# A change to a kernel

A Trainium2 kernel in raw Bass. Each change is traced through the code before it is run; then its result is given, and at the end why.

## The inputs

From the reference program:

~~~python
kernel_name = 'mk_adaln_attn_ffn_d1_seqx_r4_74dc9a'
~~~

The reference program's inputs, by name, type and shape:

~~~text
x: float32 [64, 64, 256]
itok_B_0_15: int32 [64]
itok_B_0_3: int32 [64]
L0_cond_weight: float32 [16, 256, 256]
L0_cond_bias: float32 [16, 256]
L0_attn_Wq: float32 [256, 256]
L0_attn_bq: float32 [256]
L0_attn_Aq: float32 [8, 256]
L0_attn_Bq: float32 [256, 8]
L0_attn_Wk: float32 [256, 256]
L0_attn_bk: float32 [256]
L0_attn_Ak: float32 [8, 256]
L0_attn_Bk: float32 [256, 8]
L0_attn_Wv: float32 [256, 256]
L0_attn_bv: float32 [256]
L0_attn_Av: float32 [8, 256]
L0_attn_Bv: float32 [256, 8]
L0_attn_Wo: float32 [256, 256]
L0_attn_bo: float32 [256]
L0_attn_Ao: float32 [8, 256]
L0_attn_Bo: float32 [256, 8]
L0_attn_rezero: float32 [1]
L0_cond2_lora_A: float32 [4, 16, 256]
L0_cond2_lora_B: float32 [4, 256, 16]
L0_cond2_lang_embed: float32 [4, 256]
L0_ffn_Ws1: float32 [256, 1024]
L0_ffn_bs1: float32 [1024]
L0_ffn_Ws2: float32 [512, 256]
L0_ffn_bs2: float32 [256]
L0_ffn_We1: float32 [12, 256, 1536]
L0_ffn_be1: float32 [12, 1536]
L0_ffn_We2: float32 [12, 768, 256]
L0_ffn_be2: float32 [12, 256]
L0_ffn_Wr: float32 [256, 12]
L0_ffn_br: float32 [12]
~~~

## The kernel

This version passes the check below. Parts that the changes do not touch are left out, as marked.

~~~python
import numpy as np
import concourse.bass as bass
from concourse import mybir
from contextlib import ExitStack
P = 128
B, S, D = 64, 64, 256
H, HD = 16, 16
NCAT, NLANG, RANK, LR = 16, 4, 16, 8
NE, HR, HS = 12, 768, 512
TAU = 1.5
TOK = B * S
NT = TOK // P
KC = D // P
U = 2 * P
# ... lines 15 to 21 stand in the diff
NJ, NJS = HR // 2 // P, HS // 2 // P
CW = 2 * P
UNITS = NE * NJ + NJS
# ... lines 25 to 35 stand in the diff
    f32, bf16, i32, u32 = mybir.dt.float32, mybir.dt.bfloat16, mybir.dt.int32, mybir.dt.uint32
    ALU, ACT, AX = mybir.AluOpType, mybir.ActivationFunctionType, mybir.AxisListType
    ds = bass.ds
    a = args
    out_rows = out
    ctx = ExitStack()
    with ctx:
        def sb(name, shape, dt=f32):
            return ctx.enter_context(nc.sbuf_tensor(name, shape, dt))
# ... lines 45 to 51 stand in the diff
            col[name] = consts[:, at:at + n]
            at += n
        ident = col["ident"]
        w1m = sb("w1_merged", [P, UNITS * CW])
        w1b = sb("w1_bias", [P, UNITS * P], bf16)
        langB = sb("lang_rows", [P, B], bf16)
        lrows = sb("token_rows", [P, NT, TWP])
        ltT = sb("token_rows_T", [P, TOK])
# ... lines 60 to 66 stand in the diff
        bs2_bc = sb("bs2_bc", [P, D])
        ws2 = sb("ws2", [P, HS // P, D])
        sh_x = sb("unit_rows_T", [P, 2, U])
        sh_lang = sb("unit_lang", [P, 2, U // S], bf16)
        arena = sb("arena", [P, SCRATCH + NT * D])
# ... lines 72 to 94 left out
        cond_w = [cut(2, KC, D) for _ in range(2)]
        cT = cut(KC, P)
        qT = cut(KC, P)
        kD = cut(KC, 2, P)
# ... lines 99 to 106 stand in the diff
        x2T = cut(KC, P)
        trow = cut(2, NLANG, RANK)
        lrow = cut(NLANG, NE)
        smax = cut(H)
        rsum = cut(H)
        wm = [cut(KC, D) for _ in range(4)]
# ... lines 113 to 126 left out
        lang_hot = cut(NT, NLANG)
        lang_tmp = cut(B)
        ali_f = cut(ALI)
        ali = cut(ALI // 2).bitcast(bf16)
        ba = sb("ba", [P, KC, NLR + 32])
# ... lines 132 to 140 stand in the diff
        r_n, r_tiles, r_end, r_base, r_one = [cut(NE) for _ in range(5)]
        r_et = cut(NS, NE)
        r_cmp = r_et.rearrange("p t e -> p (t e)")[:, 0:NE * NT].rearrange("p (e t) -> p e t", e=NE)
        r_ef = cut(NS)
        chosen = cut(NT * NE // 2).bitcast(bf16)
        zero_row = be2_bc[:, 0:TWP]
# ... lines 147 to 161 left out
        s_row = [cut(TWP) for _ in range(RING)]
# ... lines 163 to 166 left out
        w1x = [cut(NJ * CW) for _ in range(2)]
        w1bx = [cut(NJ * P // 2) for _ in range(2)]
        gated_be2 = [cut(D) for _ in range(2)]
        cut = Cut(stage)
# ... lines 171 to 177 stand in the diff
        d_be1, d_ws2 = sem("d_be1"), sem("d_ws2")
# ... lines 179 to 185 stand in the diff
         t_ps, t_sb, tT_ps, tT_sb, lg_sb, kept_t, kept_x2) = [sem(n) for n in (
             "c_ps c_ok cT_ps cT_sb xbo_sb xres_sb q_ps q_sb kv_ps k_sb v_sb s_ps max_sb shift_sb "
# ... lines 188 to 194 stand in the diff
        d_add = sem("d_add")
        w1x_ok, w1bx_ok, wide_ok = [sem(f"w1x_ok{j}") for j in range(NJ)], sem("w1bx_ok"), sem("wide_ok")
        (rowT_ps, rowT_sb, h_ps, g_ok, act_ok, gb_ok, y_ps, y_ok) = [sem(n) for n in (
            "rowT_ps", "rowT_sb", "h_ps", "g_ok", "act_ok", "gb_ok", "y_ps", "y_ok")]
        d_out_low, d_out_high, d_dummy = [sem(n) for n in ("d_out_low", "d_out_high", "d_dummy")]
        shx_ok, sh_ps, shg_ok, sha_ok, shy_ps, comb_ok = [sem(n) for n in (
            "shx_ok", "sh_ps", "shg_ok", "sha_ok", "shy_ps", "comb_ok")]
        first_loads = [
# ... lines 203 to 213 stand in the diff
        low_tiles = 2 * overlap[0]
        assert low_tiles * D >= NE * E2 - SCRATCH
        def copy_first(engine, copy, t, s, j):
            e = engine.value_load(expert_of[0:1, ds(t, 1)], min_val=0, max_val=NE - 1)
            copy(w1x[s % 2][:, j * CW:(j + 1) * CW], w1m[:, ds(e * (NJ * CW) + j * CW, CW)]).then_inc(w1x_ok[j], 1)
        n_merge = UNITS
        block = ctx.enter_context(nc.Block())
# ... lines 221 to 250 stand in the diff
            load_be1(0)
            load_tile(2, False)
            load_first(2, first_of(0, 2))
            load_tile(3, True)
            sp.dma_start(ws2[:, :, :].rearrange("p k n -> p (k n)"), a["ws2"]).then_inc(d_ws2, 16)
            for i in range(1, 3):
                load_tile(i + 3, i == 2)
                sp.wait_ge(merge_ps, i)
                load_first(i - 1, first_of(0, i - 1))
            def two_steps(e, more):
                i = 2 * e + 3
                load_tile(i + 3, False)
                sp.wait_ge(l_sum, e + 1)
                load_be1(e + 1)
                if more:
                    for j in (0, 1):
                        sp.wait_ge(merge_ps, 3 * e + (j + 3))
                        load_first(j, first_of(e + 1, j))
                load_tile(i + 4, True)
                if more:
                    sp.wait_ge(merge_ps, 3 * e + 5)
# ... lines 272 to 277 left out
            sp.wait_ge(lg_sb, NT)
            sp.wait_ge(kept_t, NT)
            sp.wait_ge(kept_x2, NT)
            sp.wait_ge(tT_sb, NT)
            def store_out(n, d_out):
                sp.wait_ge(comb_ok, n + 1)
                sp.dma_start(out_rows[ds(n * P, P), :], x2res[:, ds(n * D, D)]).then_inc(d_out, 16)
            def load_second(e):
                sp.dma_start(arena[:, ds(e * E2, E2)], a["we2"][ds(e, 1), :, :].rearrange("o p n -> (o p) n")
                             ).then_inc(d_w2, 16)
# ... lines 288 to 291 left out
            sp.wait_ge(d_out_low, 16 * low_tiles)
            for e in overlap:
                load_second(e)
            with sp.Fori(overlap[0], NT // 2 - 2) as u:
                for v in range(2):
                    store_out(2 * u + v, d_out_high)
            sp.wait_ge(r_done, 1)
            sp.dma_start(be2_bc[:, :], a["L0_ffn_be2"].rearrange("e n -> (e n)").partition_broadcast(P)
# ... lines 300 to 323 stand in the diff
                pool.wait_ge(d_x[s], turn(i, odd))
                if not (isinstance(i, int) and i < 2):
                    pool.wait_ge(x2_sb, i - 1)
                nc.gpsimd.tensor_tensor(x_res[s], x_in[s][:, 0:D], bo_rz, ALU.add).then_inc(xbo_sb, 1)
            def residual_c(i, odd):
                s = int(odd)
                pool.wait_ge(c_ok, i + 1)
                pool.wait_ge(xbo_sb, i + 1)
                nc.gpsimd.tensor_tensor(x_res[s], x_res[s], c_sb, ALU.add).then_inc(xres_sb, 1)
            def keep(i, odd):
                pool.wait_ge(x2_sb, i + 1)
                nc.gpsimd.tensor_tensor(x2res[:, ds(i * D, D)], x2[int(odd)], bs2_bc[:, :], ALU.add).then_inc(kept_x2, 1)
# ... lines 336 to 338 left out
            def cut_bias(g, units, dst):
# ... lines 340 to 342 left out
                nc.gpsimd.tensor_tensor(l_ps[:, 0:n], l_ps[:, 0:n], l_be1[:, 0:n], ALU.add).then_inc(l_sum, 1)
                pool.wait_ge(l_sum, g + 1)
                nc.gpsimd.tensor_tensor(l_high[:, 0:n], l_ps[:, 0:n], col["past_high"].to_broadcast([P, n]),
                                        ALU.mult).then_inc(l_cut, 1)
                pool.wait_ge(l_cut, 4 * g + 1)
                nc.gpsimd.tensor_tensor(l_rest[:, 0:n], l_ps[:, 0:n], l_high[:, 0:n], ALU.subtract).then_inc(l_cut, 1)
                pool.wait_ge(l_cut, 4 * g + 2)
                nc.gpsimd.tensor_tensor(l_mid[:, 0:n], l_rest[:, 0:n], col["past_mid"].to_broadcast([P, n]),
                                        ALU.mult).then_inc(l_cut, 1)
# ... lines 352 to 381 stand in the diff
            with pool.Fori(0, NE) as e:
                tile_steps(2 * e + 3, True)
                tile_steps(2 * e + 4, False)
                cut_bias(e + 1, NJ, w1b[:, ds(e * (NJ * P), NJ * P)])
            for i in range(2 * NE + 3, NT):
# ... lines 387 to 416 stand in the diff
            for t in range(2):
                copy_last(t)
            pool.wait_ge(d_out_low, 16 * low_tiles)
            pool.wait_ge(d_out_high, 16 * (NT - low_tiles))
            for t in range(NS):
                if t + 2 < NS:
                    pool.wait_ge(h_ps, 2 * t + 2)
# ... lines 424 to 434 stand in the diff
                act.wait_ge(merge_ps, n + 1)
                if cut_before is not None:
                    act.wait_ge(l_cut, cut_before)
                copy(w1m[:, ds(at_col, CW)], ps[:, 6, 0:CW])
                copy(l_ps[:, j * P:(j + 1) * P], ps[:, 6, CW:CW + P]).then_inc(merge_sb, 1)
            act.wait_ge(s_sp1, 1)
            copy(wr[0:NLR + NLANG, :], ps[0:NLR + NLANG, 6, 0:NE]).then_inc(s_sp1c, 1)
# ... lines 442 to 451 left out
            def exps(i):
                act.wait_ge(shift_sb, i + 1)
                nc.scalar.activation(probs, probs, ACT.Exp).then_inc(prob_sb, 1)
            def pT_copy(i):
                act.wait_ge(pT_ps, 2 * i + 1)
                copy(probsT[:, 0:4, :].rearrange("p a n -> p (a n)"), ps[:, 0, :]).then_inc(pTa_sb, 1)
# ... lines 458 to 463 left out
            def tT_copy(i):
                act.wait_ge(tT_ps, i + 1)
                copy(ltT[:, ds(i * P, P)], ps[:, 7, 0:P]).then_inc(tT_sb, 1)
# ... lines 467 to 498 left out
            def unit_copy(u, half):
                copy(sh_x[:, half, :], ltT[:, ds(u * U, U)])
                copy(sh_lang[:, half, :], langB[:, ds(u * (U // S), U // S)]).then_inc(shx_ok, 1)
# ... lines 502 to 522 left out
            def widen(t, s, arrived):
                act.wait_ge(d_row[s], arrived)
# ... lines 525 to 528 left out
                copy(s_wide[s % 2][:, P:2 * P].rearrange("p (d n) -> p d n", n=BW),
                     s_row[s][:, NLR:TWP].unsqueeze(1).to_broadcast([P, P // BW, BW])).then_inc(wide_ok, 1)
# ... lines 531 to 543 left out
            act.wait_ge(sh_ps, 2 * (TOK // U))
# ... lines 545 to 553 left out
        def _(dve):
            links = [0]
            def link(ins):
                links[0] += 1
                ins.then_inc(chain, 1)
                dve.wait_ge(chain, links[0])
            V = nc.vector
            dve.wait_ge(d_first, ALL_FIRST)
            V.tensor_copy(ali, ali_f).then_inc(s_const, 1)
            V.tensor_copy(tri_b[:, :], col["tri"]).then_inc(s_const, 1)
            V.tensor_copy(lang_tmp, lang_b[:, :])
            link(V.tensor_copy(lang_f, lang_i[:, :]))
            V.tensor_scalar(langB[:, :], lang_tmp, col["lang_row"], col["one_row"], ALU.is_equal, ALU.add)
            for lang in range(NLANG):
                V.tensor_scalar(lang_hot[:, :, lang], lang_f, float(lang), None, ALU.is_equal)
            dve.wait_ge(s_zero, 3)
            for s in range(2):
                for h in range(2):
                    V.tensor_copy(vD[s][:, :, :, 32 + h],
                                  col["kv"][:, h:h + 1].unsqueeze(2).to_broadcast([P, 2, 8]))
# ... lines 574 to 582 stand in the diff
                if n < 3:
                    ins.then_inc(s_mrgc, 1)
                else:
                    link(ins)
                    V.tensor_scalar(flat, flat, rz, None, ALU.mult).then_inc(s_mrgc, 1)
            def c_add(i, odd):
                s = int(odd)
                dve.wait_ge(c_ps, i + 1)
                dve.wait_ge(d_cb[s], 2 * turn(i, odd))
                if not isinstance(i, int) or i > 0:
                    dve.wait_ge(xres_sb, i)
                V.tensor_tensor(c_sb, ps[:, 5, 0:D], cond_bias[s], ALU.add).then_inc(c_ok, 1)
# ... lines 595 to 612 left out
            def shift(i):
                dve.wait_ge(s_ps, i + 1)
                V.tensor_reduce(smax.rearrange("p (g h) -> p g h", g=4), scores, AX.X, ALU.max).then_inc(max_sb, 1)
# ... lines 616 to 618 left out
                V.tensor_tensor(probs.rearrange("p (g h k) -> p g h k", g=4, k=S), scores,
                                smax.rearrange("p (g h) -> p g h", g=4).unsqueeze(3).to_broadcast([P, 4, 4, S]),
                                ALU.subtract).then_inc(shift_sb, 1)
            def pT_copy(i):
                dve.wait_ge(pT_ps, 2 * i + 2)
                V.tensor_copy(probsT[:, 4:8, :].rearrange("p a n -> p (a n)"), ps[:, 1, :]).then_inc(pTv_sb, 1)
            o_acc = ps[:, 2, 0:8 * 34].rearrange("p (a n) -> p a n", n=34)
            def normalize(i):
# ... lines 627 to 629 left out
                V.tensor_tensor(onorm.rearrange("p (a h d) -> p a h d", h=2, d=HD),
                                o_acc[:, :, 0:32].rearrange("p a (h d) -> p a h d", h=2),
                                rsum.rearrange("p (a h) -> p a h", h=2).unsqueeze(3).to_broadcast([P, 8, 2, HD]),
                                ALU.mult).then_inc(o_sb, 1)
            def x2_add(i, odd):
# ... lines 635 to 639 left out
                V.tensor_tensor(x2[s], ps[:, 7, 0:D], x_res[s], ALU.add).then_inc(x2_sb, 1)
            def lang_routers():
                dve.wait_ge(s_sp1c, 1)
                V.tensor_tensor(r_lang[0:TW, :].rearrange("p (l n) -> p l n", l=NLANG),
                                wr[0:TW, :].unsqueeze(1).to_broadcast([TW, NLANG, NE]),
                                col["block"][0:TW, :].rearrange("p (l n) -> p l n", l=NLANG),
                                ALU.mult).then_inc(r_lang_ok, 1)
            def router_consts():
# ... lines 648 to 651 left out
                V.tensor_scalar(e_bc.rearrange("p l n -> p (l n)"),
                                ps[:, 6, KC * NLANG * NE:(KC + 1) * NLANG * NE], 1.0 / TAU, None,
                                ALU.mult).then_inc(ar_sb, 1)
# ... lines 655 to 660 left out
            def t_mask(i):
# ... lines 662 to 668 left out
                V.tensor_tensor(trow, t_all[:, :, 0:RANK].unsqueeze(1).to_broadcast([P, 2, NLANG, RANK]),
                                hot.unsqueeze(1).unsqueeze(3).to_broadcast([P, 2, NLANG, RANK]), ALU.mult).then_inc(t_sb, 1)
            def logit_sum(i):
                dve.wait_ge(t_sb, i + 1)
                V.tensor_reduce(logits[:, ds(i, 1), :].rearrange("p o n -> p (o n)"),
                                lrow.rearrange("p l n -> p n l"), AX.X, ALU.add).then_inc(lg_sb, 1)
            def tile_steps(i, odd, first=False):
# ... lines 676 to 683 left out
                if not first:
                    t_mask(i - 1)
                normalize(i)
                if two_more:
                    c_add(i + 2, odd)
# ... lines 689 to 697 stand in the diff
            tile_steps(0, False, first=True)
            router_consts()
            tile_steps(1, True)
# ... lines 701 to 719 left out
            def chosen_experts():
                V.tensor_tensor(chosen.rearrange("p (t e) -> p t e", e=NE), r_m1, r_m2, ALU.add).then_inc(r_chosen, 1)
                V.tensor_tensor(r_d, r_max2, r_max1, ALU.subtract).then_inc(r_gap, 1)
            def expert_bases():
# ... lines 724 to 729 left out
                link(V.tensor_tensor_scan(r_end, r_one, r_tiles, 0.0, ALU.mult, ALU.add))
                link(V.tensor_tensor(r_base, r_end, r_tiles, ALU.subtract))
            def slot_bases():
                link(V.scalar_tensor_tensor(out=r_a, in0=r_base.unsqueeze(1).to_broadcast([P, NT, NE]),
                                            scalar=float(P), in1=ps[:, 6, 0:NT * NE].rearrange("p (t e) -> p t e", e=NE),
# ... lines 735 to 743 stand in the diff
                link(V.reciprocal(gate[:, 0, :], r_s))
                V.tensor_tensor(gate[:, 1, :], gate[:, 0, :], r_d, ALU.mult).then_inc(r_gates, 1)
            def tile_experts():
                link(V.tensor_tensor(r_et, r_base.unsqueeze(1).to_broadcast([P, NS, NE]),
                                     col["slot_tile"].unsqueeze(2).to_broadcast([P, NS, NE]), ALU.is_le))
                link(V.tensor_reduce(r_ef, r_et, AX.X, ALU.add))
                V.tensor_scalar(expert_of[:, :], r_ef[0:1, :], -1.0, None, ALU.add).then_inc(r_done, 1)
            def sh_multiply(u, half):
                for hf in range(2):
                    dve.wait_ge(shg_ok, 2 * u + (hf + 1))
                    V.tensor_tensor(sh_aT[half][:, 2 * hf:2 * hf + 2, :].rearrange("p k n -> p (k n)"), ps[:, hf, :],
                                    sh_g[hf], ALU.mult).then_inc(sha_ok, 1)
            def combine(u, v, half):
                n = 2 * u + v
                dve.wait_ge(shy_ps, n + 1)
                V.tensor_tensor(x2res[:, ds(n * D, D)], x2res[:, ds(n * D, D)], ps[:, 4 + v, half * D:(half + 1) * D],
                                ALU.add).then_inc(comb_ok, 1)
# ... lines 761 to 766 left out
            dve.wait_ge(d_zero, 16)
# ... lines 768 to 777 left out
            sh_multiply(2, 0)
            expert_bases()
            slot_bases()
            for v in range(2):
# ... lines 782 to 811 stand in the diff
                V.tensor_copy(s_rowT[s % 2], ps[:, 7, 0:P])
                V.tensor_copy(s_langT[s % 2], ps[:, 7, P:2 * P]).then_inc(rowT_sb, 1)
            def multiply(t, s, hf):
                dve.wait_ge(g_ok, 2 * t + (hf + 1))
                V.tensor_tensor(actT_sb[s % 2][:, hf, :], ps[:, hf, 0:HH], g_sb[hf], ALU.mult).then_inc(act_ok, 1)
            def gate_bias(t, s):
# ... lines 818 to 820 left out
                V.tensor_scalar(gated_be2[s % 2], be2_bc[:, ds(e * D, D)], s_row[s][:, W_COL:W_COL + 1], None,
                                ALU.mult).then_inc(gb_ok, 1)
            def add_bias(t, s):
                dve.wait_ge(y_ps, t + 1)
                dve.wait_ge(gb_ok, t + 1)
                if not (isinstance(t, int) and t < YR):
                    dve.wait_ge(d_add, 16 * t - 16 * (YR - 1))
                V.scalar_tensor_tensor(out=y_sb[s % YR], in0=ps[:, 4 + s % 2, 0:D],
                                       scalar=s_row[s][:, W_COL:W_COL + 1], in1=gated_be2[s % 2],
                                       op0=ALU.mult, op1=ALU.add).then_inc(y_ok, 1)
# ... lines 831 to 843 left out
            dve.wait_ge(sh_ps, 2 * (TOK // U))
# ... lines 845 to 847 left out
            dve.wait_ge(d_be2, 16)
            routed_tiles(0, first=True)
            with dve.Fori(1, NS // RING) as q:
                routed_tiles(q)
            routed_tiles(NS // RING, last=True)
            add_bias(NS - 1, (NS - 1) % RING)
# ... lines 854 to 871 stand in the diff
                for c in range(KC):
                    mm(ps[:, 6, c * n:(c + 1) * n], a_rows[:, c * P:(c + 1) * P], r_lang[0:NLR, :], start=True, stop=True)
                mm(ps[:, 6, KC * n:(KC + 1) * n], ones_f[NLR:TW, :], r_lang[NLR:TW, :], start=True,
                   stop=True).then_inc(ar_ps, 1)
            def condition(i, odd):
                s = int(odd)
                pe.wait_ge(d_x[s], turn(i, odd))
                pe.wait_ge(d_cw[s], 2 * turn(i, odd))
                if not isinstance(i, int) or i > 0:
                    pe.wait_ge(q_sb, i)
                for b in range(2):
                    for k in range(KC):
                        last = mm(ps[b * S:(b + 1) * S, 5, 0:D], xT[s][:, k, b * S:(b + 1) * S],
                                  cond_w[s][:, b, k, :], start=(k == 0), stop=(k == KC - 1))
                last.then_inc(c_ps, 1)
            def c_transpose(i):
                pe.wait_ge(c_ok, i + 1)
# ... lines 889 to 896 stand in the diff
                def transposed(w, bank, at):
                    for m in range(KC):
                        for k in range(KC):
                            last = mm(ps[:, bank, at + m * P:at + (m + 1) * P], wm[w][:, k, m * P:(m + 1) * P], cT[:, k, :],
# ... lines 901 to 906 stand in the diff
                        for k in range(KC):
                            last = mm(ps[h * S:(h + 1) * S, 4, D + b * P:D + (b + 1) * P].rearrange(
# ... lines 909 to 914 stand in the diff
                pe.wait_ge(k_sb, i + 1)
                if not isinstance(i, int) or i > 0:
                    pe.wait_ge(pTa_sb, i)
# ... lines 918 to 987 left out
            def tile_steps(i, odd, first=False, merge_a=None, merge_b=None):
# ... lines 989 to 1005 left out
                if not first:
                    low_rank(i - 1)
                attend(i, odd)
                if not first:
# ... lines 1010 to 1023 stand in the diff
            tile_steps(1, True, merge_b=(0, 0, 16))
            tile_steps(2, False, merge_b=(1, 1, 16))
            with pe.Fori(0, NE) as e:
# ... lines 1027 to 1069 left out
            def ranks():
# ... lines 1071 to 1076 left out
                mm(ps[:, 7, 0:n], ones_b[:, :], chosen, start=True, stop=True).then_inc(r_rank, 1)
            def shared_next(u, half):
                for hf in range(2):
                    hidden(u + 1, 1 - half, hf)
                shared_out(u, half)
            pe.wait_ge(tT_sb, NT)
            pe.wait_ge(d_ws2, 16)
            shared_out(0, 0)
            for hf in range(2):
# ... lines 1086 to 1094 stand in the diff
                pe.wait_ge(wide_ok, t + 1)
                if not isinstance(t, int) or t > 0:
                    pe.wait_ge(rowT_sb, t)
                tr(ps[:, 7, 0:P], s_wide[s % 2][:, 0:P], ident)
                tr(ps[:, 7, P:2 * P], s_wide[s % 2][:, P:2 * P], ident).then_inc(rowT_ps, 1)
            def first_layer(t, s):
# ... lines 1101 to 1104 left out
                for j in range(NJ):
                    at = slice(j * P, (j + 1) * P)
# ... lines 1107 to 1138 left out
            pe.wait_ge(d_w2, 16 * NE)
# ... lines 1140 to 1148 left out
def shape_constants():
    c = np.zeros((P, sum(CONST_COLS.values())), np.float32)
    at, p = 0, np.arange(P)
    cols = {
# ... lines 1153 to 1157 left out
        "slot_tile": np.broadcast_to(np.arange(NS), (P, NS)),
        "block": np.repeat(np.where(p[:, None] < NLR, p[:, None] // RANK == np.arange(NLANG), np.where(
            p[:, None] < NLR + NLANG, p[:, None] - NLR == np.arange(NLANG), p[:, None] == TW - 1)), NE, axis=1),
        "past_high": p[:, None] % 32 // BW >= 1,
# ... lines 1162 to 1167 stand in the diff
        at += n
    ali = np.zeros((P, ALI), np.float32)
    for g in range(4):
        slopes = np.array([0.5 ** (m * 8 + g * 2 + h) for m in range(2) for h in range(2)])
# ... lines 1172 to 1176 left out
def layouts(inputs):
# ... lines 1178 to 1183 left out
    at = {}
    pos = 0
    for name, n in SMALL_COLS.items():
        at[name] = slice(pos, pos + n)
# ... lines 1188 to 1205 left out
    return {
        "x_both": np.concatenate([x, xT], axis=2), "small": small,
        "itok_B_0_15": g["itok_B_0_15"],
        "lang_of": np.repeat(g["itok_B_0_3"].reshape(NT, 2).T, S, axis=0),
# ... lines 1210 to 1217 stand in the diff
        "bo_rows": np.broadcast_to(g["L0_attn_bo"], (P, D)), "bs2_rows": np.broadcast_to(g["L0_ffn_bs2"], (P, D)),
        "be1_rows": be1.reshape(NE + 1, P, NJ * P), "we1": we1, "ws1": ws1,
        "we2": g["L0_ffn_We2"].reshape(NE, HR // P, P, D).transpose(0, 2, 1, 3).reshape(NE, P, -1),
        "ws2": g["L0_ffn_Ws2"].reshape(HS // P, P, D).transpose(1, 0, 2).reshape(P, -1),
# ... lines 1222 to 1239 left out
~~~

## The check

Each version is built for the chip and then run in the instruction-level simulator with its race detector on. The run must end, and the outputs must be finite and agree with the reference within bounds. A version can fail by a data race, a semaphore race, a deadlock, NaN or inf, wrong values, a read of memory that it has not written, or a refusal by the build. The simulator fills memory that was never written with NaN and refuses most reads of bytes that still belong to an earlier tile. The race detector takes semaphore waits and drains, with what follows from them, as order. Queue order serves between TensorE's matmuls and transposes, except in the row-tile case below; on another engine it does not order a compute instruction's write after an earlier compute instruction's read, whatever the distance. It also counts as data races, when nothing orders them, two engines on one PSUM bank and 32-partition quadrant, reads included; two matmuls from different row tiles of one tiling mode into one bank and quadrant; and two Pool instructions in which different Q7 cores both read or both write the same 16 partitions, the cores being counted from each operand's start partition. A wait on an engine's compute instruction covers its earlier compute instructions. Most reads of SBUF or PSUM bytes last written under another tensor's name are refused, padding included.

## Change 1, to the kernel above

~~~diff
--- before.py
+++ after.py
@@ -15,7 +15,7 @@
 NLR = NLANG * RANK
 TW = NLR + NLANG + 1
 TWP = 72
-W_COL, ID_COL = TW, TW + 1
+W_COL = TW
 BW = TWP - NLR
 RN = RANK + NE
 NS = (2 * TOK + NE * (P - 1)) // P
@@ -25,11 +25,15 @@
 HH = NJ * P
 E2 = HR // P * D
 SCRATCH = 14240
+PAIRS, TB = 2 * NT, 4
+BATCHES = PAIRS // TB
+PAD_ROW = 2 * TOK
 RING = 6
 YR = 3
 NEG = -3.0e38
 CONST_COLS = dict(ident=P, tri=P, kmask=2, kv=2, count_down=NE, tile_start=NT, slot_tile=NS,
-                  block=NLANG * NE, past_high=1, past_mid=1, lang_row=1, one_row=1)
+                  block=NLANG * NE, past_high=1, past_mid=1, lang_row=1, one_row=1,
+                  in_tile=P, part_back=1, pad_row=1, id_high=2 * PAIRS)
 SMALL_COLS = dict(wr_raw=KC * NE, bq=KC, bk=KC, rz=1, wr=NE)
 ALI = P + 4 * S
 def adaln_attn_moe(nc, args, out):
@@ -45,7 +49,7 @@
         def sem(name):
             return ctx.enter_context(nc.semaphore(name))
         x2_dram = nc.dram_tensor("x2_dram", [TOK, D], f32).ap()
-        slot_rows = nc.dram_tensor("slot_rows", [NS * P, TWP], f32).ap()
+        gated_rows = nc.dram_tensor("gated_rows", [PAD_ROW + P, TWP], f32).ap()
         consts = sb("consts", [P, sum(CONST_COLS.values())])
         col, at = {}, 0
         for name, n in CONST_COLS.items():
@@ -60,7 +64,15 @@
         logits = sb("logits", [P, NT, NE])
         lgc = sb("logit_consts", [P, NT, NE])
         gate = sb("gate", [P, 2, NT])
-        slot = sb("slot", [P, 2, NT], u32)
+        slot_f = sb("slot", [P, 2, NT])
+        slot_i = sb("slot_int", [P, PAIRS], i32)
+        slot_tile = sb("slot_tile_of", [P, PAIRS])
+        slot_pos = sb("slot_position", [P, PAIRS])
+        hot_tile = sb("hot_tile", [P, TB, NS])
+        hot_pos = [sb(f"hot_position{b}", [P, TB, P], bf16) for b in range(2)]
+        hot_id = [sb(f"hot_id{b}", [P, TB, 2, NS], bf16) for b in range(2)]
+        from_row = sb("from_row", [P, NS], u32)
+        to_row = sb("to_row", [P, NS], u32)
         expert_of = sb("expert_of", [1, NS], i32)
         be2_bc = sb("be2_bc", [P, NE * D])
         stage = sb("stage", [P, NJ * 1024])
@@ -99,8 +111,7 @@
         vD = [cut(2, 8, 34) for _ in range(2)]
         probs = cut(1024)
         probsT = cut(8, P)
-        low_a = probs[0:LR, :].rearrange("p (n d) -> p n d", n=4)
-        low_b = probsT[0:LR, :, :].rearrange("p a n -> p (a n)").rearrange("p (n d) -> p n d", n=4)
+        low = probs[:, 0:2 * D]
         onorm = cut(D)
         oT = cut(KC, P)
         x2 = [cut(D) for _ in range(2)]
@@ -132,9 +143,9 @@
         cat_i = sb("cat_i", [1, B], i32)
         lang_i = sb("lang_i", [P, NT], i32)
         lang_b = sb("lang_b", [P, B], i32)
-        tok_id = sb("tok_id", [P, NT + 1], i32)
         tri_b = sb("tri_b", [P, P], bf16)
         ones_b = sb("ones_b", [P, P], bf16)
+        id_parts = col["id_high"].rearrange("p (n v) -> p n v", v=2)
         cut = Cut(be2_bc)
         r_a, r_b, r_m1, r_m2 = [cut(NT, NE) for _ in range(4)]
         r_max1, r_max2, r_s, r_d = [cut(NT) for _ in range(4)]
@@ -171,7 +182,9 @@
         sh_g = [cut(2 * U) for _ in range(2)]
         sh_aT = [cut(HS // P, U) for _ in range(2)]
         ps = ctx.enter_context(nc.psum_tensor("ps", [P, 8, 512], f32))
-        d_cat, d_first, d_wT, d_zero = [sem(n) for n in ("d_cat", "d_first", "d_wT", "d_zero")]
+        d_cat, d_first, d_low, d_bs2, d_zero = [sem(n) for n in ("d_cat", "d_first", "d_low", "d_bs2", "d_zero")]
+        d_wT = [sem(f"d_wT{c}") for c in "qkvo"]
+        s_ones = sem("s_ones")
         d_x = [sem(f"d_x{s}") for s in range(2)]
         d_cw = [sem(f"d_cw{s}") for s in range(2)]
         d_cb = [sem(f"d_cb{s}") for s in range(2)]
@@ -179,7 +192,7 @@
         s_const, s_hot, s_sp1, s_sp1c, s_mrg, s_mrgc, r_lang_ok, ar_ps, ar_sb = [sem(n) for n in (
             "s_const", "s_hot", "s_sp1", "s_sp1c", "s_mrg", "s_mrgc", "r_lang_ok", "ar_ps", "ar_sb")]
         l_sum, l_cut = sem("l_sum"), sem("l_cut")
-        s_zero, s_id, s_pad = sem("s_zero"), sem("s_id"), sem("s_pad")
+        s_zero, s_row_rest, s_pad = sem("s_zero"), sem("s_row_rest"), sem("s_pad")
         chain = sem("chain")
         (c_ps, c_ok, cT_ps, cT_sb, xbo_sb, xres_sb, q_ps, q_sb, kv_ps, k_sb, v_sb, s_ps, max_sb, shift_sb,
          prob_sb, pT_ps, pTa_sb, pTv_sb, o_ps, rsum_sb, o_sb, oT_ps, oT_sb, att_ps, x2_sb, x2T_ps, x2T_sb,
@@ -188,7 +201,8 @@
              "prob_sb pT_ps pTa_sb pTv_sb o_ps rsum_sb o_sb oT_ps oT_sb att_ps x2_sb x2T_ps x2T_sb "
              "t_ps t_sb tT_ps tT_sb lg_sb kept_t kept_x2").split()]
         d_stage = [sem(f"d_stage{j}") for j in range(NJ)]
-        d_w2, d_be2, d_scatter, gate_col = sem("d_w2"), sem("d_be2"), sem("d_scatter"), sem("gate_col")
+        d_w2, d_be2, d_gated, gate_col = sem("d_w2"), sem("d_be2"), sem("d_gated"), sem("gate_col")
+        tile_hot, ids_hot, ids_ps, ids_sb = sem("tile_hot"), sem("ids_hot"), sem("ids_ps"), sem("ids_sb")
         merge_ps, merge_sb, r_gap, r_exp, r_chosen, r_rank, r_slots, r_gates, r_done = [sem(n) for n in (
             "merge_ps", "merge_sb", "r_gap", "r_exp", "r_chosen", "r_rank", "r_slots", "r_gates", "r_done")]
         d_row = [sem(f"d_row{s}") for s in range(RING)]
@@ -203,11 +217,8 @@
             (consts[:, :], a["consts"]), (small, a["small"]), (ali_f, a["alibi"]),
             (aT.rearrange("p c l n -> p (c l n)"), a["lora_aT"]), (a_rows, a["lora_a"]), (ba[:, :, :].rearrange("p c n -> p (c n)"), a["lora_ba"]),
             (lang_i[:, :], a["lang_of"]), (lang_b[:, :], a["lang_rows"]), (bv_half, a["bv_half"]), (bo_bc, a["bo_rows"])]
-        weight_loads = [
-            (low_a.rearrange("r n d -> r (n d)"), a["low_a"]), (low_b.rearrange("r n d -> r (n d)"), a["low_b"]),
-            (bs2_bc[:, :], a["bs2_rows"])]
-        weight_loads += [(wm[n].rearrange("p c n -> p (c n)"), a["wT"][n]) for n in range(4)]
-        ALL_FIRST, ALL_WEIGHTS = 16 * len(first_loads), 16 * len(weight_loads)
+        ALL_FIRST = 16 * len(first_loads)
+        PROJECTIONS = (1, 2, 0, 3)
         def turn(i, odd):
             return 8 * i + (8 if odd else 16)
         overlap = [e for e in range(NE) if (e + 1) * E2 > SCRATCH]
@@ -221,30 +232,35 @@
         @block.sync
         def _(sp):
             sp.dma_start(cat_i[:, :], a["itok_B_0_15"].unsqueeze(0)).then_inc(d_cat, 16)
-            for dst, src in weight_loads[0:2]:
-                sp.dma_start(dst, src).then_inc(d_wT, 16)
             def load_first(j, src):
                 sp.dma_start(stage_w[j].rearrange("p c r n -> p (c r n)"), src).then_inc(d_stage[j], 16)
             def first_of(e, j):
                 return a["we1"][ds(e, 1), j, :, :].rearrange("o p n -> (o p) n")
-            sp.wait_ge(d_cat, 16)
-            def load_tile(i, odd):
-                s = int(odd)
-                if not (isinstance(i, int) and i < 2):
-                    sp.wait_ge(xbo_sb, i - 1)
-                    sp.wait_ge(c_ok, i - 1)
+            def load_x(i, s):
                 sp.dma_start(x_in[s], a["x_both"][ds(i, 1), :, :].rearrange("o p n -> (o p) n")).then_inc(d_x[s], 16)
+            def load_condition(i, s):
                 for b in range(2):
                     cat = sp.value_load(cat_i[0:1, ds(i * 2 + b, 1)], min_val=0, max_val=NCAT - 1)
                     sp.dma_start(cond_w[s][:, b].rearrange("p c n -> p (c n)"), a["cond_w"][ds(cat, 1), :, :].rearrange(
                         "o p n -> (o p) n")).then_inc(d_cw[s], 16)
                     sp.dma_start(cond_bias[s][b * S:(b + 1) * S, :], a["L0_cond_bias"][ds(cat, 1), :].rearrange(
                         "o n -> (o n)").partition_broadcast(S)).then_inc(d_cb[s], 16)
+            def load_tile(i, odd):
+                if not (isinstance(i, int) and i < 2):
+                    sp.wait_ge(xbo_sb, i - 1)
+                    sp.wait_ge(c_ok, i - 1)
+                load_x(i, int(odd))
+                load_condition(i, int(odd))
             def load_be1(g):
                 sp.dma_start(l_be1, a["be1_rows"][ds(g, 1), :, :].rearrange("o p n -> (o p) n")).then_inc(d_be1, 16)
-            load_tile(0, False)
-            for dst, src in weight_loads[2:]:
-                sp.dma_start(dst, src).then_inc(d_wT, 16)
+            load_x(0, 0)
+            for n in PROJECTIONS[0:2]:
+                sp.dma_start(wm[n].rearrange("p c n -> p (c n)"), a["wT"][n]).then_inc(d_wT[n], 16)
+            sp.wait_ge(d_cat, 16)
+            load_condition(0, 0)
+            for n in PROJECTIONS[2:]:
+                sp.dma_start(wm[n].rearrange("p c n -> p (c n)"), a["wT"][n]).then_inc(d_wT[n], 16)
+            sp.dma_start(bs2_bc[:, :], a["bs2_rows"]).then_inc(d_bs2, 16)
             load_tile(1, True)
             for j in range(NJS):
                 load_first(j, a["ws1"][j])
@@ -300,24 +316,12 @@
                          ).then_inc(d_be2, 16)
             for n in range(NT - 4, NT):
                 store_out(n, d_out_high)
-            def load_rows(t, s):
-                if not (isinstance(t, int) and t < RING):
-                    sp.wait_ge(d_add, 16 * t - 16 * (RING - 1))
-                sp.dma_start(s_row[s], slot_rows[ds(t * P, P), :]).then_inc(d_row[s], 16)
-            sp.wait_ge(d_scatter, 16 * 2 * NT)
-            for s in range(RING):
-                load_rows(s, s)
-            with sp.Fori(1, NS // RING) as q:
-                for s in range(RING):
-                    load_rows(RING * q + s, s)
-            for s in range(NS % RING):
-                load_rows(NS - NS % RING + s, s)
         @block.gpsimd
         def _(pool):
+            nc.gpsimd.memset(ones_b[:, :], 1.0).then_inc(s_ones, 1)
             nc.gpsimd.memset(lrows[:, :, :], 0.0).then_inc(s_zero, 1)
             for s in range(2):
                 nc.gpsimd.memset(vD[s], 0.0).then_inc(s_zero, 1)
-            nc.gpsimd.memset(ones_b[:, :], 1.0).then_inc(s_zero, 1)
             nc.gpsimd.memset(ones_f, 1.0).then_inc(s_zero, 1)
             def residual(i, odd):
                 s = int(odd)
@@ -352,30 +356,23 @@
                 pool.wait_ge(l_cut, 4 * g + 3)
                 nc.gpsimd.tensor_tensor(dst, l_rest[:, 0:n], l_mid[:, 0:n], ALU.subtract).then_inc(l_cut, 1)
             nc.gpsimd.memset(be2_bc[:, 0:TWP + D], 0.0).then_inc(s_pad, 1)
-            nc.gpsimd.iota(tok_id[:, :], pattern=[[P, NT + 1]], base=0, channel_multiplier=1).then_inc(s_id, 1)
             pool.wait_ge(s_zero, 1)
-            pool.wait_ge(s_id, 1)
-            pool.wait_ge(s_pad, 1)
-            nc.gpsimd.tensor_copy(zero_row[:, ID_COL:ID_COL + 1].bitcast(i32), tok_id[:, NT:NT + 1]).then_inc(s_pad, 1)
-            nc.gpsimd.tensor_copy(lrows[:, :, ID_COL:ID_COL + 1].rearrange("p t o -> p (t o)").bitcast(i32),
-                                  tok_id[:, 0:NT]).then_inc(s_id, 1)
-            nc.gpsimd.memset(lrows[:, :, TW - 1:TW], 1.0).then_inc(s_id, 1)
+            nc.gpsimd.memset(lrows[:, :, TW - 1:TW], 1.0).then_inc(s_row_rest, 1)
             pool.wait_ge(s_hot, 1)
-            nc.gpsimd.tensor_copy(lrows[:, :, NLR:NLR + NLANG], lang_hot).then_inc(s_id, 1)
+            nc.gpsimd.tensor_copy(lrows[:, :, NLR:NLR + NLANG], lang_hot).then_inc(s_row_rest, 1)
             residual(0, False)
             residual(1, True)
             residual_c(0, False)
             residual_c(1, True)
-            pool.wait_ge(s_pad, 2)
-            pool.dma_start(slot_rows.rearrange("(t p) n -> p t n", p=P),
-                           zero_row.unsqueeze(1).to_broadcast([P, NS, TWP])).then_inc(d_zero, 16)
+            pool.wait_ge(s_pad, 1)
+            pool.dma_start(gated_rows[PAD_ROW:PAD_ROW + P, :], zero_row).then_inc(d_zero, 16)
             pool.dma_start(out_rows[TOK:TOK + P, :], zero_out).then_inc(d_dummy, 16)
             def tile_steps(i, odd, last=False):
                 if not last:
                     residual(i + 1, not odd)
                     residual_c(i + 1, not odd)
                 keep(i - 1, not odd)
-            pool.wait_ge(d_wT, ALL_WEIGHTS)
+            pool.wait_ge(d_bs2, 16)
             tile_steps(1, True)
             tile_steps(2, False)
             cut_bias(0, NJS, w1b[:, NE * NJ * P:])
@@ -387,30 +384,34 @@
                 tile_steps(i, i % 2 == 1, last=(i == NT - 1))
             keep(NT - 1, True)
             pool.wait_ge(kept_t, NT)
-            pool.wait_ge(s_id, 4)
-            pool.wait_ge(d_zero, 16)
+            pool.wait_ge(s_row_rest, 2)
             pool.wait_ge(r_gates, 1)
             for k in range(2):
-                pool.wait_ge(r_slots, k + 1)
                 nc.gpsimd.tensor_copy(lrows[:, :, W_COL:W_COL + 1].rearrange("p t o -> p (t o)"),
                                       gate[:, k, :]).then_inc(gate_col, 1)
                 pool.wait_ge(gate_col, k + 1)
-                for i in range(NT):
-                    pool.indirect_dma_start(slot_rows, bass.IndirectOffsetOnAxis(slot[:, k, i:i + 1], 0),
-                                            lrows[:, i, :], None).then_inc(d_scatter, 16)
-                pool.wait_ge(d_scatter, 16 * NT * (k + 1))
+                pool.dma_start(gated_rows[k * TOK:(k + 1) * TOK, :].rearrange("(t p) n -> p t n", p=P),
+                               lrows[:, :, :]).then_inc(d_gated, 16)
+                pool.wait_ge(d_gated, 16 * k + 16)
+            def load_rows(t, s):
+                pool.indirect_dma_start(s_row[s], None, gated_rows,
+                                        bass.IndirectOffsetOnAxis(from_row[:, t:t + 1], 0)).then_inc(d_row[s], 16)
             def add_rows(t, s):
                 pool.wait_ge(y_ok, t + 1)
                 if t > 0:
                     pool.wait_ge(d_add, 16 * t)
                 pool.wait_ge(d_dummy, 16)
                 pool.indirect_dma_start(out_rows,
-                                        bass.IndirectOffsetOnAxis(s_row[s][:, ID_COL:ID_COL + 1].bitcast(u32), 0),
+                                        bass.IndirectOffsetOnAxis(to_row[:, t:t + 1], 0),
                                         y_sb[t % YR], None, compute_op=ALU.add).then_inc(d_add, 16)
             def copy_last(t):
                 copy_first(pool, nc.gpsimd.tensor_copy, t, t, 2)
                 e = pool.value_load(expert_of[0:1, ds(t, 1)], min_val=0, max_val=NE - 1)
                 nc.gpsimd.tensor_copy(w1bx[t % 2].bitcast(bf16), w1b[:, ds(e * (NJ * P), NJ * P)]).then_inc(w1bx_ok, 1)
+            pool.wait_ge(d_zero, 16)
+            pool.wait_ge(ids_sb, 2)
+            for s in range(RING):
+                load_rows(s, s)
             pool.wait_ge(r_done, 1)
             pool.wait_ge(sh_ps, 2 * (TOK // U))
             pool.wait_ge(l_cut, 4 * (NE + 1))
@@ -424,11 +425,15 @@
                     copy_last(t + 2)
                 if t > 0:
                     add_rows(t - 1, (t - 1) % RING)
+                    if t - 1 + RING < NS:
+                        load_rows(t - 1 + RING, (t - 1) % RING)
             add_rows(NS - 1, (NS - 1) % RING)
             pool.wait_ge(d_add, 16 * NS)
         @block.scalar
         def _(act):
             copy = nc.scalar.copy
+            for n in range(4):
+                act.dma_start(low[32 * n:32 * n + LR, :], a["low"][n]).then_inc(d_low, 16)
             for dst, src in first_loads:
                 act.dma_start(dst, src).then_inc(d_first, 16)
             def merge_copy(n, j, at_col, cut_before=None):
@@ -574,9 +579,9 @@
             V.tensor_scalar(bq_quarter, bq_col, 0.25, None, ALU.mult)
             V.tensor_scalar(bo_rz, bo_bc, rz, None, ALU.mult).then_inc(s_hot, 1)
             dve.wait_ge(s_hot, 1)
-            def low_rank_weight(n):
-                dve.wait_ge(s_mrg, n + 1)
-                dve.wait_ge(d_wT, ALL_WEIGHTS)
+            def low_rank_weight(at, n):
+                dve.wait_ge(s_mrg, at + 1)
+                dve.wait_ge(d_wT[n], 16)
                 flat = wm[n].rearrange("p c n -> p (c n)")
                 ins = V.scalar_tensor_tensor(out=flat, in0=ps[:, n, :], scalar=1.0 / LR, in1=flat,
                                              op0=ALU.mult, op1=ALU.add)
@@ -689,9 +694,9 @@
                 if not first:
                     logit_sum(i - 1)
             c_add(0, False)
+            for at, n in enumerate(PROJECTIONS):
+                low_rank_weight(at, n)
             lang_routers()
-            for n in range(4):
-                low_rank_weight(n)
             k_spread(0)
             v_spread(0, False)
             c_add(1, True)
@@ -735,9 +740,43 @@
                                             op0=ALU.mult, op1=ALU.add))
             def slots(k, hot):
                 link(V.tensor_tensor(r_b, hot, r_a, ALU.mult))
-                link(V.tensor_reduce(r_s, r_b, AX.X, ALU.add))
-                V.tensor_copy(slot[:, k, :], r_s).then_inc(r_slots, 1)
-                dve.wait_ge(r_slots, k + 1)
+                link(V.tensor_reduce(slot_f[:, k, :], r_b, AX.X, ALU.add))
+            def slot_parts():
+                both = slot_f[:, :, :].rearrange("p k t -> p (k t)")
+                link(V.tensor_copy(slot_i[:, :], both))
+                link(V.tensor_scalar(slot_i[:, :], slot_i[:, :], 7, None, ALU.logical_shift_right))
+                link(V.tensor_copy(slot_tile[:, :], slot_i[:, :]))
+                link(V.scalar_tensor_tensor(out=slot_pos[:, :], in0=slot_tile[:, :], scalar=-float(P), in1=both,
+                                            op0=ALU.mult, op1=ALU.add))
+                link(V.tensor_scalar(id_parts[:, :, 1], slot_pos[:, :], col["part_back"], None, ALU.subtract))
+            def hot_ids(q):
+                at = ds(q * TB, TB)
+                if not isinstance(q, int) or q > 0:
+                    dve.wait_ge(ids_hot, q)
+                V.tensor_tensor(hot_tile[:, :, :], col["slot_tile"].unsqueeze(1).to_broadcast([P, TB, NS]),
+                                slot_tile[:, at].unsqueeze(2).to_broadcast([P, TB, NS]),
+                                ALU.is_equal).then_inc(tile_hot, 1)
+                return at
+            def hot_batch(q, buf):
+                at = hot_ids(q)
+                if not isinstance(q, int) or q > 1:
+                    dve.wait_ge(ids_ps, q - 1)
+                V.tensor_tensor(hot_pos[buf][:, :, :], col["in_tile"].unsqueeze(1).to_broadcast([P, TB, P]),
+                                slot_pos[:, at].unsqueeze(2).to_broadcast([P, TB, P]), ALU.is_equal)
+                dve.wait_ge(tile_hot, q + 1)
+                V.tensor_tensor(hot_id[buf][:, :, :, :],
+                                hot_tile[:, :, :].unsqueeze(2).to_broadcast([P, TB, 2, NS]),
+                                id_parts[:, at, :].unsqueeze(3).to_broadcast([P, TB, 2, NS]),
+                                ALU.mult).then_inc(ids_hot, 1)
+            def row_numbers():
+                dve.wait_ge(ids_ps, BATCHES)
+                high, low_part = ps[:, 6, 0:NS], ps[:, 6, NS:2 * NS]
+                u, v = hot_tile[:, 0, :], hot_tile[:, 1, :]
+                link(V.tensor_scalar(u, high, -float(P), col["pad_row"], ALU.mult, ALU.add))
+                link(V.tensor_tensor(u, u, low_part, ALU.subtract))
+                V.tensor_copy(from_row[:, :], u).then_inc(ids_sb, 1)
+                link(V.tensor_scalar(v, u, float(TOK), -float(TOK), ALU.is_ge, ALU.mult))
+                V.tensor_tensor(to_row[:, :], u, v, ALU.add).then_inc(ids_sb, 1)
             def gates():
                 dve.wait_ge(r_exp, 1)
                 link(V.tensor_scalar(r_s, r_d, 1.0, None, ALU.add))
@@ -782,30 +821,36 @@
                 combine(1, v, 1)
             sh_multiply(3, 1)
             slots(0, r_m1)
+            slots(1, r_m2)
             for v in range(2):
                 combine(2, v, 0)
+            slot_parts()
+            sh_multiply(4, 0)
             gates()
-            sh_multiply(4, 0)
-            slots(1, r_m2)
             for v in range(2):
                 combine(3, v, 1)
-            sh_multiply(5, 1)
-            for v in range(2):
-                combine(4, v, 0)
-            tile_experts()
-            sh_multiply(6, 0)
-            for v in range(2):
-                combine(5, v, 1)
-            def shared_two(w, last=False):
+            def shared_two(w, last=False, batch=None):
+                if batch is not None:
+                    hot_batch(batch, 0)
                 sh_multiply(2 * w + 1, 1)
+                if batch is not None:
+                    hot_batch(batch + 1, 1)
                 for v in range(2):
                     combine(2 * w, v, 0)
+                if batch is not None:
+                    hot_batch(batch + 2, 0)
                 if not last:
                     sh_multiply(2 * w + 2, 0)
+                if batch is not None:
+                    hot_batch(batch + 3, 1)
                 for v in range(2):
                     combine(2 * w + 1, v, 1)
-            with dve.Fori(3, TOK // U // 2 - 1) as w:
-                shared_two(w)
+            shared_two(2, batch=0)
+            with dve.Fori(3, 2 + BATCHES // 4) as w:
+                shared_two(w, batch=4 * w - 8)
+            tile_experts()
+            shared_two(2 + BATCHES // 4)
+            row_numbers()
             shared_two(TOK // U // 2 - 1, last=True)
             def rowT_copy(t, s):
                 dve.wait_ge(rowT_ps, t + 1)
@@ -854,18 +899,24 @@
         @block.tensor
         def _(pe):
             mm, tr = nc.tensor.matmul, nc.tensor.transpose
-            def setup_products():
+            def warm(n):
+                for _ in range(n):
+                    mm(ps[:, 7, 0:P], ones_b[:, :], ones_b[:, :], start=True, stop=True)
+            def router_rows():
                 pe.wait_ge(d_first, ALL_FIRST)
                 for c in range(KC):
                     last = mm(ps[0:NLR + NLANG, 6, 0:NE], ba[:, c, 0:NLR + NLANG], wr_raw[:, c, :], start=(c == 0),
                               stop=(c == KC - 1))
                 last.then_inc(s_sp1, 1)
-                pe.wait_ge(d_wT, ALL_WEIGHTS)
-                for n in range(4):
-                    for k in range(KC):
-                        last = mm(ps[:, n, k * D:(k + 1) * D], low_a[:, n, k * P:(k + 1) * P], low_b[:, n, :],
+            def low_rank_products():
+                pe.wait_ge(d_low, 16 * 4)
+                for k in range(KC):
+                    for n in PROJECTIONS:
+                        r = slice(32 * n, 32 * n + LR)
+                        last = mm(ps[:, n, k * D:(k + 1) * D], low[r, k * P:(k + 1) * P], low[r, D:2 * D],
                                   start=True, stop=True)
-                    last.then_inc(s_mrg, 1)
+                        if k == KC - 1:
+                            last.then_inc(s_mrg, 1)
             def router_products():
                 pe.wait_ge(r_lang_ok, 1)
                 n = NLANG * NE
@@ -889,8 +940,10 @@
                 for c in range(KC):
                     last = tr(ps[:, 5, c * P:(c + 1) * P], c_sb[:, c * P:(c + 1) * P], ident)
                 last.then_inc(cT_ps, 1)
-            def project(i):
+            def project(i, first=False):
                 pe.wait_ge(cT_sb, i + 1)
+                if first:
+                    pe.wait_ge(s_mrgc, 1)
                 if not isinstance(i, int) or i > 0:
                     pe.wait_ge(k_sb, i)
                     pe.wait_ge(v_sb, i)
@@ -901,6 +954,8 @@
                                       start=(k == 0), stop=(k == KC - 1))
                     return last
                 transposed(1, 4, 0)
+                if first:
+                    pe.wait_ge(s_mrgc, 2)
                 wv = [wm[2][:, k, :].rearrange("p (h two d) -> p two h d", two=2, d=HD) for k in range(KC)]
                 for b in range(2):
                     for h in range(2):
@@ -909,6 +964,8 @@
                                 "p (h d) -> p h d", d=HD), cT[:, k, b * S:(b + 1) * S], wv[k][:, h],
                                 start=(k == 0), stop=(k == KC - 1))
                 last.then_inc(kv_ps, 1)
+                if first:
+                    pe.wait_ge(s_mrgc, 3)
                 transposed(0, 5, D).then_inc(q_ps, 1)
             def score(i):
                 pe.wait_ge(q_sb, i + 1)
@@ -1010,14 +1067,18 @@
                     row_transpose(i - 1)
                 if two_more:
                     condition(i + 2, odd)
+            pe.wait_ge(s_ones, 1)
+            warm(40)
+            low_rank_products()
+            warm(36)
             condition(0, False)
-            setup_products()
+            router_rows()
             c_transpose(0)
+            project(0, first=True)
+            condition(1, True)
             pe.wait_ge(s_mrgc, 4)
             pe.wait_ge(s_sp1c, 1)
-            pe.wait_ge(s_zero, 5)
-            project(0)
-            condition(1, True)
+            pe.wait_ge(s_zero, 4)
             router_products()
             tile_steps(0, False, first=True)
             pe.wait_ge(ar_sb, 1)
@@ -1086,9 +1147,26 @@
                 hidden(2, 0, hf)
             ranks()
             shared_out(1, 1)
-            with pe.Fori(1, TOK // U // 2 - 1) as w:
-                shared_next(2 * w, 0)
-                shared_next(2 * w + 1, 1)
+            def row_ids(q, buf):
+                pe.wait_ge(ids_hot, q + 1)
+                for j in range(TB):
+                    last = mm(ps[:, 6, 0:2 * NS], hot_pos[buf][:, j, :],
+                              hot_id[buf][:, j, :, :].rearrange("p v t -> p (v t)"),
+                              start=(isinstance(q, int) and q + j == 0),
+                              stop=(isinstance(q, int) and q == BATCHES - 1 and j == TB - 1))
+                last.then_inc(ids_ps, 1)
+            def shared_two(w, batch=None):
+                for half in range(2):
+                    shared_next(2 * w + half, half)
+                    if batch is not None:
+                        for b in range(2):
+                            row_ids(batch + (2 * half + b), b)
+            shared_two(1)
+            shared_two(2, batch=0)
+            with pe.Fori(3, 1 + BATCHES // 4) as w:
+                shared_two(w, batch=4 * w - 8)
+            shared_two(1 + BATCHES // 4, batch=BATCHES - 4)
+            shared_two(2 + BATCHES // 4)
             shared_next(TOK // U - 2, 0)
             shared_out(TOK // U - 1, 1)
             def rows_transpose(t, s):
@@ -1162,6 +1240,10 @@
         "past_mid": p[:, None] % 32 // BW >= 2,
         "lang_row": np.where(p % BW < NLANG, p % BW, -1)[:, None],
         "one_row": (p % BW == NLANG)[:, None],
+        "in_tile": np.broadcast_to(p, (P, P)), "part_back": (p - P)[:, None],
+        "pad_row": (PAD_ROW + p)[:, None],
+        "id_high": np.stack([np.broadcast_to(PAIRS - 1 - np.arange(PAIRS), (P, PAIRS)), np.zeros((P, PAIRS))],
+                            axis=2).reshape(P, -1),
     }
     for name, n in CONST_COLS.items():
         c[:, at:at + n] = cols[name]
@@ -1210,8 +1292,7 @@
         "cond_w": g["L0_cond_weight"].reshape(NCAT, KC, P, D).transpose(0, 2, 1, 3).reshape(NCAT, P, -1),
         "L0_cond_bias": g["L0_cond_bias"],
         "wT": np.stack([by_k(g[f"L0_attn_W{c}"].T) for c in "qkvo"]),
-        "low_a": np.concatenate([g[f"L0_attn_A{c}"] for c in "qkvo"], axis=1),
-        "low_b": np.concatenate([g[f"L0_attn_B{c}"].T for c in "qkvo"], axis=1),
+        "low": np.stack([np.concatenate([g[f"L0_attn_A{c}"], g[f"L0_attn_B{c}"].T], axis=1) for c in "qkvo"]),
         "lora_aT": lora_aT.reshape(P, -1), "lora_a": lora_a, "lora_ba": by_k(ba),
         "lang_rows": np.broadcast_to(g["itok_B_0_3"], (P, B)),
         "bv_half": np.repeat(bv, S, axis=1).reshape(P, P),
~~~

### Trace

1. The hunks, in order.
- Constants: `ID_COL` goes. `PAIRS=64`, `TB=4`, `BATCHES=16`, `PAD_ROW=8192` and four constant columns arrive.
- DRAM: `slot_rows` becomes `gated_rows` [8320, 72].
- SBUF: `slot_f`, `slot_i`, `slot_tile`, `slot_pos`, `hot_tile`, `hot_pos`, `hot_id`, `from_row`, `to_row` arrive and `tok_id` goes. `low` lies in `probs`.
- Semaphores: `d_wT` is split; `d_low`, `d_bs2`, `s_ones`, `s_row_rest`, `d_gated`, `tile_hot`, `ids_hot`, `ids_ps`, `ids_sb` arrive.
- SP: loads are reordered and `load_rows` is removed.
- Pool: two plain row stores, gathers by `from_row`, scatters by `to_row`.
- ACT: four `low` loads.
- DVE: weight order, slot splitting, one-hot batches, `row_numbers`, `tile_experts` moved.
- PE: `warm` in bank 7, row-tiled low-rank products in banks 0-3, `row_ids` in bank 6.
- Layouts: the new constants and `low`.

2. Start of PE. `warm` reads `ones_b` after `s_ones` 1, the first Pool memset. It writes bank 7, whose readers come much later behind PE semaphores. `s_zero` now totals lrows, two vD and `ones_f` = 4, matching `pe.wait_ge(s_zero, 4)`. DVE's wait for 3 still means lrows and both vD, and Pool's wait for 1 still means lrows.

3. Low-rank operands. Each `a["low"][n]` is [8, 512], A beside B.T, loaded at partitions 32n to 32n+7. `d_low` 64 is the full sum of four DMAs. The matmuls read exactly those rows. Could different row tiles meet in one bank? Tile 32n writes only bank n, for both k, so no. Start partition 96 is among the row positions the Trainium skill's TensorE page gives. `probs` is next overwritten by the later softmax work, behind `s_mrg` and the projection chain.

4. Weight order. In the k=1 pass `s_mrg` rises for n = 1, 2, 0, 3, and DVE's `low_rank_weight(at, n)` waits at+1 and `d_wT[n]` 16. `s_mrgc` 1, 2, 3, 4 then mean wm[1], wm[2], wm[0], wm[3]. `project(0, first=True)` waits 1 before `transposed(1, ...)`, 2 before wv, 3 before `transposed(0, ...)`; PE waits 4 before `tile_steps`. DVE reads bank 1 while PE may be in bank 2, which is another bank.

5. Could the new start deadlock? PE: products, `condition(0)`, `router_rows` (`s_sp1`), then `c_transpose` waiting on `c_ok`. DVE: `c_add(0)`, four weights, then `lang_routers` on `s_sp1c`. ACT copies after `s_sp1`. Each wait points to something issued earlier on its engine, with no cycle. `condition(0)` uses only `d_x` and `d_cw` data; `ident` is first read after `d_first`. `bs2_bc` is first read in `keep(0)`, after `d_bs2`.

6. Arithmetic of the ids. Column n = k*32+t. The high part is 63-n and the low part is pos-(p-128), range 1 to 255; bf16 holds both exactly. A filled slot gives 8192+pos-128(63-n)-(pos-p+128) = 128n+p, the row in `gated_rows`. An empty one gives 8192+pos, a zero row. `to_row` subtracts 4096 where u>=4096: 4096..8191 goes to 0..4095, and 8192+p goes to the dummy row 4096+p. Rows stay unique within a tile. NS = 9716//128 = 75, so 2*NS = 150 columns fit one bank.

7. The shift. `slot_i` is int32 and 7 is a Python int. The scalar-operand page states that shifts run in raw-bit mode with a raw immediate. Whether the builder encodes 7 as an integer is not shown, a small remaining doubt. The conversions on both sides are exact.

8. Batch counts. DVE: `shared_two(2, batch=0)`, then w=3,4,5 with batch 4, 8, 12, sixteen in all. Then come w=6, `row_numbers` and w=7. PE: w=2 batch 0, w=3,4 batches 4 and 8, w=5 batch 12, then w=6, `shared_next(14,0)` and `shared_out(15,1)`. Units agree: DVE w=2 multiplies 5 and 6 and combines 4 and 5.

9. Cycle over buffers? First trip: DVE batch 0, multiply 5 (PE `hidden(5)` precedes `shared_out(4)`), batch 1, combine 4. PE then runs `row_ids(0)` and `row_ids(1)`. DVE batch 2 waits `ids_ps` 1; multiply 6 needs `hidden(6)`, behind `row_ids(1)`, whose batch is already made. Batch 3 waits `ids_ps` 2; combine 5 follows `shared_out(5)`. Batch 4 waits 3, from `row_ids(2)`, which needs only `ids_hot` 3. Middle trip q=8: `ids_hot` 8, `ids_ps` 7, buffer 0 freed by batch 6. Last, q=15 waits `ids_ps` 14. No cycle.

10. Races in a batch. `hot_tile` is rewritten after `ids_hot` q, so its reader has finished. The multiply waits `tile_hot` q+1. `hot_pos` precedes the signalled multiply on DVE, so `ids_hot` covers it. `row_numbers` waits `ids_ps` 16 before reusing `hot_tile`. Its chain links u and v, and `ids_sb` 2 covers both index tensors.

11. Bank 6. `start` is true only at q=0, j=0; register trips give false; `stop` falls at q=15, j=3. The older reader, `slot_bases`, is linked before any `ids_hot`. Visible shared work uses banks 0, 1, 4, 5; the `hidden` body is left out, and 8 products of 256 columns fill four banks.

12. Stores and gathers. The second `W_COL` copy follows `d_gated` 16; the loop ends at 32. `s_row_rest` 2, `kept_t` and `gate_col` cover lrows. `d_zero` covers the pad rows. All gather sources are thus ordered before `from_row` is used. Indices reach at most 8319, inside 8320 rows.

13. Does the first gather overwrite live data? `load_rows(s, s)` now precedes `pool.wait_ge(sh_ps, 32)`, and the cut holding `s_row` is left out. If that storage were `ltT`, the visible cuts after it (w1x 1536, w1bx 384, gated_be2 512) put `s_row` below column 1664, units up to 6, whose copies precede `ids_sb` through PE and DVE. This rests on an unseen line.

14. Ring reuse. `load_rows(t+5)` follows `y_ok` t, after `add_bias(t-1)`; widening is earlier in that chain. The scatter no longer reads `s_row`, so the lost `d_add` wait is not needed. Loads 6 to 74 are issued at t=1 to 69, each slot's earlier increment already consumed.

15. `tile_experts` comes after the loop. `r_base` stays intact because SP overwrites `be2_bc` only after `r_done`. SP's stores up to tile 27 do not hold DVE. `gates` needs only `r_exp` and still finishes before `r_done`.

16. Space. Growth: constants 1032, slot tensors 768, `hot_tile` 1200, `hot_pos` 2048, `hot_id` 2400, row numbers 600, less 132 = 7916 bytes. The visible allocations sum to about 211,400 bytes (arena 89,728, w1m 38,912, ltT 16,384, stage and be2_bc 12,288 each, the rest smaller) against about 208 KiB. That leaves about 1.4 KB for whatever unprinted lines allocate, so the total cannot be closed.

17. Weighing. No printed line shows a race, cycle or wrong index. The riskiest new access is the early gather into `s_row`, held by `pool.wait_ge(ids_sb, 2)` and the `d_gated` waits. Tight space and the shift immediate remain as doubts. The forecast is a pass.

Verdict before the run: it passes the check (chance of passing: 77 in 100).

### Result

The version passed the check. It also gave the right result on a Trainium2 chip.

## Why change 1 passed

A near version failed with a data race:

~~~text
RaceCondition: Single-core race (core 0)
WRITE(be2_bc) without proper synchronization with prior op READ(be2_bc) which is DVE instruction #621, but this WRITE is only synchronized with DVE instructions through #617. The current op is SDMA packets on HWDGE queue of SP (qSPDynamicHW) engines 0,1,2,3,4,5,6,7,8,9,10,11,12,13,14,15 (#258 on engine 0).
[cut]
~~~

From that version to this one:

~~~diff
--- before.py
+++ after.py
@@ -772,5 +772,5 @@
                 dve.wait_ge(ids_ps, BATCHES)
                 high, low_part = ps[:, 6, 0:NS], ps[:, 6, NS:2 * NS]
-                u, v = r_ef, r_et[:, :, 0]
+                u, v = hot_tile[:, 0, :], hot_tile[:, 1, :]
                 link(V.tensor_scalar(u, high, -float(P), col["pad_row"], ALU.mult, ALU.add))
                 link(V.tensor_tensor(u, u, low_part, ALU.subtract))
~~~

The easiest break is scratch lifetime around `r_done`. After `sp.wait_ge(r_done, 1)`, SP loads `L0_ffn_be2` over all of `be2_bc`, and the router scratch (`r_ef`, `r_et`) is cut from that buffer. This change puts `tile_experts()`, whose last instruction increments `r_done`, after the batch loop but still ahead of `shared_two(2 + BATCHES // 4)` and the new `row_numbers()`. Anything in `row_numbers` must therefore lie outside `be2_bc`. It does: `u, v = hot_tile[:, 0, :], hot_tile[:, 1, :]`, and `hot_tile` is its own `sb` tensor. Its last reader, the batch 15 multiply, is covered by `dve.wait_ge(ids_ps, BATCHES)`.

The near version had `u, v = r_ef, r_et[:, :, 0]`, inside `be2_bc`. Its message reports SP's DMA write synchronized with DVE only through #617 while DVE #621 reads `be2_bc`. The two versions differ only in where `u` and `v` lie, so #621 is one of `row_numbers`' instructions that read them. #617 need not be the `r_done` increment: before it waits for `r_done`, SP has waited for `comb_ok` 28 to store tile 27, and that increment is the last combine of `shared_two(2 + BATCHES // 4)`, directly before `row_numbers()`. The message names neither line.

The deciding rule comes from the code and the message. `r_done` covers DVE work up to its increment and nothing later, and SP's earlier wait for `comb_ok` 28 reaches only to the last combine before `row_numbers`. The other users shown of the scratch in `be2_bc`, such as `slots` and `gates`, precede `tile_experts`. `slot_parts` and the batches work on `slot_f`, `slot_i`, `slot_tile`, `slot_pos` and `id_parts`, which are outside `be2_bc`.

The trace in hindsight. The forecast was right. Step 10 came nearest: `row_numbers` waits for `ids_ps` 16 before reusing `hot_tile`. Step 15 noted that SP overwrites `be2_bc` only after `r_done`, but checked only `r_base` and `gates`. Neither step asked whether the scratch of `row_numbers`, which runs after that release, lay in `be2_bc`.

The pass settles the doubts over the shift by 7 in step 7 and the space in step 16, where about 1.5 KB was left. Steps 11 and 13 rested on left-out lines: the `hidden` body and the cut that holds `s_row`. The runs met no fault at either.

To carry over. When work is moved or added after the semaphore that releases a buffer to a DMA, check where each of its scratch operands is cut from, since that semaphore covers none of the engine's instructions after its increment.
